# A change to a kernel

A Trainium2 kernel in Tile for eight cores. Each change is traced through the code before it is run; then its result is given, and at the end why.

## The inputs

From the reference program:

~~~python
kernel_name = 'mk_seq_postln_d1_jaxref_r4_67778f'
~~~

The reference program's inputs, by name, type and shape, before any split over the cores:

~~~text
L0_attn_x: bfloat16 [8, 512, 256]
L0_attn_Wqkv: bfloat16 [256, 768]
L0_attn_Wo: bfloat16 [256, 256]
L0_attn_bo: bfloat16 [256]
L0_ffn_ln1_w: bfloat16 [256]
L0_ffn_ln1_b: bfloat16 [256]
L0_ffn_w_qkv: bfloat16 [256, 768]
L0_ffn_w_proj: bfloat16 [256, 256]
L0_ffn_ln2_w: bfloat16 [256]
L0_ffn_ln2_b: bfloat16 [256]
L0_ffn_gate_w: bfloat16 [256, 8]
L0_ffn_gate_b: bfloat16 [8]
L0_ffn_w1: bfloat16 [8, 256, 1024]
L0_ffn_w2: bfloat16 [8, 1024, 256]
~~~

## The kernel

This version passes the check below.

~~~python
import math
import numpy as np
import concourse.bass as bass
from concourse import mybir
A = mybir.ActivationFunctionType
ALU = mybir.AluOpType
AX = mybir.AxisListType
BF = mybir.dt.bfloat16
FP = mybir.dt.float16
F32 = mybir.dt.float32
I32 = mybir.dt.int32
T, D, H, HD, E, HID = 512, 256, 16, 16, 8, 1024
NT = T // 128
CORES = ("core_a", "core_b", "hbm")
def input_shard_spec():
    return {"L0_attn_x": (CORES, None, None)}
def _tables():
    half = HD // 2
    inv = 1.0 / 10000.0 ** (np.arange(half, dtype=np.float32) / np.float32(half))
    tok = np.arange(T, dtype=np.float32).reshape(128, NT).T.reshape(-1)
    ang = tok[None, :] * inv[:, None]
    c, s = np.cos(ang), np.sin(ang)
    ct = np.concatenate([c, c], 0)
    st = np.concatenate([-s, s], 0)
    return np.concatenate([np.tile(ct, (8, 1)), np.tile(st, (8, 1))], 1).astype(np.float32)
def kernel(tc, ins, outs):
    nc = tc.nc
    p = np.arange(128)
    blk = (p[:, None] // 16 == p[None, :] // 16).astype(np.float32)
    tri = (p[:, None] < p[None, :]).astype(np.float32)
    eye = np.eye(128, dtype=np.float32)
    mask = np.stack([(p // 16) % 2 == 0, (p // 16) % 2 == 1], 1).astype(np.float32)
    rev = np.tile(E - np.arange(E, dtype=np.float32), (128, 1))
    pj = p[:, None] + 128.0 * np.arange(4)[None, :]
    rope_d = nc.inline_tensor(_tables().astype(mybir.dt.np(BF)), name="rope_d")
    mats_d = nc.inline_tensor(np.concatenate([eye, blk, tri], 1).astype(mybir.dt.np(BF)), name="mats_d")
    eyef_d = nc.inline_tensor(np.concatenate([eye, mask, rev, pj], 1).astype(np.float32), name="eyef_d")
    iota_d = nc.inline_tensor(np.concatenate([np.tile(1.0 + np.arange(T), (128, 1)), eye], 1).astype(np.float16), name="iota_d")
    EPS = 1e-5
    with tc.sbuf_pool(name="w", bufs=1) as wp, tc.sbuf_pool(name="a", bufs=1) as ap, tc.sbuf_pool(name="r", bufs=3) as rp:
        mats = wp.tile([128, 3, 128], BF, name="mats")
        nc.sync.dma_start(out=mats[:, 0:2], in_=mats_d[:, 0:256].rearrange("p (a b) -> p a b", a=2))
        x = wp.tile([128, NT, D], BF, name="x")
        xv = ins["L0_attn_x"][0].rearrange("(p t) d -> p t d", t=NT)
        nc.scalar.dma_start(out=x[:, 0:2], in_=xv[:, 0:2])
        wqkv = wp.tile([128, 2, 3 * D], BF, name="wqkv")
        wv = ins["L0_attn_Wqkv"][:, :].rearrange("(k p) n -> p k n", p=128)
        nc.sync.dma_start(out=wqkv[:, :, 0:512], in_=wv[:, :, 0:512])
        identb, blkones, trib = mats[:, 0, :], mats[:, 1, :], mats[:, 2, :]
        rope = wp.tile([128, 2, T], BF, name="rope")
        nc.scalar.dma_start(out=x[:, 2:4], in_=xv[:, 2:4])
        nc.sync.dma_start(out=rope[:], in_=rope_d[:].rearrange("p (a b) -> p a b", a=2))
        eyef = wp.tile([128, 142], F32, name="eyef")
        nc.scalar.dma_start(out=eyef[:], in_=eyef_d[:])
        identf, revc, pjc = eyef[:, 0:128], eyef[:, 130:138], eyef[:, 138:142]
        nc.sync.dma_start(out=wqkv[:, :, 512:768], in_=wv[:, :, 512:768])
        nc.sync.dma_start(out=mats[:, 2], in_=mats_d[:, 256:384])
        iotah = wp.tile([128, T + 128], FP, name="iotah")
        nc.sync.dma_start(out=iotah[:], in_=iota_d[:])
        iota, eyeh = iotah[:, 0:T], iotah[:, T:T + 128]
        wo = wp.tile([128, 2, D], BF, name="wo")
        nc.sync.dma_start(out=wo[:], in_=ins["L0_attn_Wo"][:, :].rearrange("(k p) n -> p k n", p=128))
        bo = wp.tile([1, D], BF, name="bo")
        nc.sync.dma_start(out=bo[:], in_=ins["L0_attn_bo"][:].rearrange("(o n) -> o n", o=1))
        lnrow = wp.tile([8, 128], BF, name="lnrow")
        for i, n in enumerate(("ln1_w", "ln1_b", "ln2_w", "ln2_b")):
            nc.sync.dma_start(out=lnrow[2 * i:2 * i + 2, :], in_=ins["L0_ffn_" + n][:].rearrange("(k p) -> k p", p=128))
        wqkv2 = wp.tile([128, 2, 3 * D], BF, name="wqkv2")
        nc.sync.dma_start(out=wqkv2[:], in_=ins["L0_ffn_w_qkv"][:, :].rearrange("(k p) n -> p k n", p=128))
        wpj = wp.tile([128, 2, D], BF, name="wpj")
        nc.sync.dma_start(out=wpj[:], in_=ins["L0_ffn_w_proj"][:, :].rearrange("(k p) n -> p k n", p=128))
        gw = wp.tile([128, 2, E], BF, name="gw")
        nc.sync.dma_start(out=gw[:], in_=ins["L0_ffn_gate_w"][:, :].rearrange("(k p) n -> p k n", p=128))
        gb = wp.tile([1, E], BF, name="gb")
        nc.sync.dma_start(out=gb[:], in_=ins["L0_ffn_gate_b"][:].rearrange("(o n) -> o n", o=1))
        w1 = wp.tile([128, E, 2, HID], BF, name="w1")
        w2 = wp.tile([128, E, 8, D], BF, name="w2")
        for e in range(E):
            nc.sync.dma_start(out=w1[:, e], in_=ins["L0_ffn_w1"][e].rearrange("(k p) h -> p k h", p=128))
            nc.sync.dma_start(out=w2[:, e], in_=ins["L0_ffn_w2"][e].rearrange("(k p) h -> p k h", p=128))
        nc.scalar.preload_act_table_set("natural_log_exp_and_others")
        eps = wp.tile([128, 1], F32, name="eps")
        nc.vector.memset(eps[:], 1e-6)
        mhalf = wp.tile([128, 4], F32, name="mhalf")
        nc.gpsimd.memset(mhalf[:], -0.5)
        onesr = wp.tile([1, 128], BF, name="onesr")
        nc.vector.memset(onesr[:], 1.0)
        onesb = wp.tile([128, 128], BF, name="onesb")
        nc.gpsimd.memset(onesb[:], 1.0)
        onesh = wp.tile([128, 128], FP, name="onesh")
        nc.gpsimd.memset(onesh[:], 1.0)
        onesf = wp.tile([128, 128], F32, name="onesf")
        nc.gpsimd.memset(onesf[:], 1.0)
        onesm = wp.tile([128, 128], F32, name="onesm")
        nc.gpsimd.memset(onesm[:], 1.0 / D)
        one8 = wp.tile([128, E], F32, name="one8")
        nc.gpsimd.memset(one8[:], 1.0)
        cz = wp.tile([128, E + 1], F32, name="cz")
        nc.gpsimd.memset(cz[:], 0.0)
        vaug1, vaug2 = [], []
        for h in range(2):
            v_ = wp.tile([128, 2, H, 17], BF, name=f"vaug1_{h}")
            nc.gpsimd.memset(v_[:, :, :, 16:17], 1.0)
            vaug1.append(v_)
        for h in range(2):
            v_ = wp.tile([128, 2, H, 17], FP, name=f"vaug2_{h}")
            nc.gpsimd.memset(v_[:, :, :, 16:17], 1.0)
            vaug2.append(v_)
        wsw = wp.tile([128, 2, 2, 16, 2, 8], BF, name="wsw")
        wv4 = wqkv[:, :, 0:512].rearrange("p k (s h c i) -> p k s h c i", s=2, c=2, i=8)
        def swap(m, eng):
            hs = slice(8 * m, 8 * m + 8)
            for k in range(2):
                for c in range(2):
                    eng.tensor_copy(wsw[:, k, :, hs, c, :], wv4[:, k, :, hs, 1 - c, :])
        swap(0, nc.vector)
        swap(1, nc.gpsimd)
        wsw2 = wsw[:].rearrange("p k s h c i -> p k (s h c i)")
        rsum = ap.tile([128, 2, NT, H], F32, name="rsum")
        QUADS = [(m, par) for m in range(2) for par in range(2)]
        at_cm = tc.sbuf_pool(name="at", bufs=1)
        atp = at_cm.__enter__()
        x1 = atp.tile([128, NT, D], F32, name="x1")
        x2 = ap.tile([128, NT, D], F32, name="x2")
        x3 = ap.tile([128, NT, D], F32, name="x3")
        z2h = [ap.tile([128, 2, D], FP, name=f"z2h{h}") for h in range(2)]
        lnc = ap.tile([128, 8], F32, name="lnc")
        hT = [atp.tile([128, 2, 256], FP, name=f"hT{h}") for h in range(2)]
        xT = [atp.tile([128, 2, 256], BF, name=f"xT{h}") for h in range(2)]
        O1 = [atp.tile([128, 2, D], BF, name=f"O1_{h}") for h in range(2)]
        O2 = [atp.tile([128, 2, D], FP, name=f"O2_{h}") for h in range(2)]
        KQ = [[atp.tile([128, 2, 256], BF, name=f"k1_{m}{h}") for h in range(2)] for m in range(2)]
        KT = [[KQ[m][h][:, 0] for h in range(2)] for m in range(2)]
        QT = [[[atp.tile([128, 256], BF, name=f"q1_{m}{c}{h}") for h in range(2)] for c in range(2)] for m in range(2)]
        KT2 = [[atp.tile([128, 256], FP, name=f"k2_{m}{h}") for h in range(2)] for m in range(2)]
        QT2 = [[[atp.tile([128, 256], FP, name=f"q2_{m}{c}{h}") for h in range(2)] for c in range(2)] for m in range(2)]
        x1g = ap.tile([128, NT, E], F32, name="x1g")
        gpp = ap.tile([128, 2, E], F32, name="gpp")
        cbt = ap.tile([128, E], F32, name="cbt")
        wg = ap.tile([128, 2, 2, E], FP, name="wg")
        ohb = ap.tile([128, NT, E], BF, name="ohb")
        ps_cm = tc.psum_pool(name="ps", bufs=3)
        psp = ps_cm.__enter__()
        pm_cm = tc.psum_pool(name="pm", bufs=1)
        pmp = pm_cm.__enter__()
        def misc(shape, dt=F32):
            return pmp.tile(shape, dt, tag="m", name="m", bufs=1)
        def one(tag, shape, dt=F32):
            return (psp if tag == "s" else pmp).tile(shape, dt, tag=tag, name=tag, **({} if tag == "s" else {"bufs": 1}))
        def scores(KT, QT, ai, m, par, qh, kp):
            ss = [psp.tile([128, 2, 2, 256], F32, tag="s", name="s") for _ in range(2)]
            for kk in range(2):
                for g in range(4):
                    r = slice(32 * g, 32 * g + 32)
                    nc.tensor.matmul(ss[g // 2][:, g % 2, kk, :], KT[m][kp][r, kk * 128:(kk + 1) * 128], QT[m][par][qh][r, :], start=True, stop=True)
            out = []
            for u in range(2):
                P = atp.tile([128, 2, 2, 256], BF, tag="P", name="P", bufs=20)
                nc.scalar.activation(P[:], ss[u][:], A.Exp, scale=0.25)
                out.append(P)
            return out
        def values(Ps, V, O, ai, m, par, qh):
            av = one("av", [128, 2, 4, 17])
            rec = rp.tile([128, 2, 4], F32, tag="rec", name="rec")
            Ov = O[qh][:].rearrange("p t (m g c i) -> p t m g c i", m=2, c=2, i=16)
            for tt in range(2):
                for g in range(4):
                    h = m * 8 + 2 * g + par
                    for kt in range(NT):
                        nc.tensor.matmul(av[:, tt, g, :], Ps[kt // 2][g // 2][:, g % 2, kt % 2, tt * 128:(tt + 1) * 128], V[kt // 2][:, kt % 2, h, :], start=(kt == 0), stop=(kt == NT - 1))
                if tt == 0:
                    yield
            nc.vector.reciprocal(rec[:], av[:, :, :, 16])
            for tt in range(2):
                nc.vector.tensor_tensor(Ov[:, tt, m, :, par, :], av[:, tt, :, 0:16], rec[:, tt, :].unsqueeze(2).to_broadcast([128, 4, 16]), ALU.mult)
            den = rsum[:, ai].rearrange("p t (m c g) -> p t m c g", m=2, c=2)[:, 2 * qh:2 * qh + 2, m, par, :]
            nc.vector.tensor_copy(den, av[:, :, :, 16])
            yield
        def rsqrt(outp, inp):
            nc.gpsimd.tensor_tensor(outp, inp, mhalf[:, 0:inp.shape[1]], ALU.pow)
        def stats(mv, src):
            st = rp.tile([128, 6], F32, tag="st", name="st")
            nc.vector.bn_stats(st[:], src)
            nc.vector.bn_aggr(mv, st[:])
        def norm(out, src, mv, r):
            nc.vector.tensor_scalar(out, src, mv, r, ALU.subtract, ALU.mult)
        def xtr(h, tag):
            m_ = one(tag, [128, 2, 2, 128], BF)
            for k in range(2):
                for t in range(2):
                    nc.tensor.transpose(m_[:, k, t, :], x[:, 2 * h + t, k * 128:(k + 1) * 128], identb)
            nc.vector.tensor_copy(xT[h][:].rearrange("p a b -> p (a b)"), m_[:].rearrange("p k a b -> p (k a b)"))
        def prep(m, h, ta, tb):
            pA, pB = one(ta, [128, 2, 256]), one(tb, [128, 2, 256])
            for ps, w_ in ((pA, wqkv), (pB, wsw2)):
                for s_ in range(2):
                    off = (1 - s_) * 256 + m * 128
                    for k in range(2):
                        nc.tensor.matmul(ps[:, s_, :], w_[:, k, off:off + 128], xT[h][:, k, :], start=(k == 0), stop=(k == 1))
                yield
            rc = [rope[:, i, h * 256:(h + 1) * 256].unsqueeze(1).to_broadcast([128, 2, 256]) for i in range(2)]
            sq = rp.tile([128, 2, 256], BF, tag="sq", name="sq")
            if m == 0:
                nc.scalar.activation(sq[:], pA[:], A.Square)
            tt = rp.tile([128, 2, 2, 256], BF, tag="tt", name="tt")
            nc.vector.tensor_tensor(tt[:, 1], pB[:], rc[1], ALU.mult)
            nc.vector.tensor_tensor(tt[:, 0], pA[:], rc[0], ALU.mult)
            q = rp.tile([128, 2, 256], BF, tag="q", name="q")
            nc.vector.tensor_tensor(q[:], tt[:, 0], tt[:, 1], ALU.add)
            if m == 1:
                nc.gpsimd.tensor_tensor(sq[:], q[:], q[:], ALU.mult)
            ms = misc([128, 2, 256])
            nc.tensor.matmul(ms[:].rearrange("p a b -> p (a b)"), blkones, sq[:].rearrange("p a b -> p (a b)"), start=True, stop=True)
            l = rp.tile([128, 2, 256], F32, tag="l", name="l")
            nc.scalar.activation(l[:], ms[:], A.Ln, bias=eps[:, 0:1])
            rr = rp.tile([128, 2, 256], BF, tag="rr", name="rr")
            nc.scalar.activation(rr[:], l[:], A.Exp, scale=-0.5)
            kq = KQ[m][h]
            nc.vector.tensor_tensor(kq[:], q[:], rr[:], ALU.mult)
            for par in range(2):
                nc.vector.tensor_scalar(QT[m][par][h][:], kq[:, 1], eyef[:, 128 + par:129 + par], None, ALU.mult)
            yield
        def vproj(h):
            mv_ = misc([128, 2, D])
            for t in range(2):
                for k in range(2):
                    nc.tensor.matmul(mv_[:, t, :], xT[h][:, k, t * 128:(t + 1) * 128], wqkv[:, k, 512:768], start=(k == 0), stop=(k == 1))
            nc.vector.tensor_copy(vaug1[h][:, :, :, 0:16], mv_[:].rearrange("p t (h i) -> p t h i", h=H))
        def gate_prep():
            m_ = misc([128, 8], BF)
            nc.tensor.transpose(m_[:], lnrow[:], mats[0:8, 0, 0:8])
            nc.vector.tensor_copy(lnc[:], m_[:])
            mt = misc([128, 2, 2, 128], BF)
            for k in range(2):
                for c in range(2):
                    nc.tensor.transpose(mt[:, c, k, :], wpj[:, k, c * 128:(c + 1) * 128], identb)
            wt = rp.tile([128, 2, 2, 128], F32, tag="wt", name="wt", bufs=1)
            nc.vector.tensor_copy(wt[:], mt[:])
            yield
            gp = rp.tile([128, 2, E], F32, tag="gp", name="gp", bufs=1)
            gq = rp.tile([128, 2, E], F32, tag="gq", name="gq", bufs=1)
            for k in range(2):
                nc.vector.tensor_scalar(gp[:, k, :], gw[:, k, :], lnc[:, 4 + k:5 + k], None, ALU.mult)
                nc.vector.tensor_scalar(gq[:, k, :], gw[:, k, :], lnc[:, 6 + k:7 + k], None, ALU.mult)
            mg = misc([128, 2, E])
            for k in range(2):
                nc.tensor.matmul(mg[:, 0, :], onesm[:], gp[:, k, :], start=(k == 0), stop=(k == 1))
            for k in range(2):
                nc.tensor.matmul(mg[:, 1, :], onesf[:], gq[:, k, :], start=(k == 0), stop=False)
            nc.tensor.matmul(mg[:, 1, :], onesr[:], gb[:], start=False, stop=True)
            nc.vector.tensor_copy(cbt[:], mg[:, 1, :])
            for k in range(2):
                nc.vector.tensor_tensor(gpp[:, k, :], gp[:, k, :], mg[:, 0, :], ALU.subtract)
            yield
            mw = misc([128, 2, E])
            for k in range(2):
                for c in range(2):
                    nc.tensor.matmul(mw[:, k, :], wt[:, c, k, :], gpp[:, c, :], start=(c == 0), stop=(c == 1))
            nc.vector.tensor_copy(wg[:, 0], mw[:])
            nc.vector.tensor_tensor(wg[:, 1], mw[:], wg[:, 0], ALU.subtract)
            yield
        def post1(qh):
            t0 = 2 * qh
            u = misc([128, 2, D])
            mo = one("av", [128, 2, 2, 128], BF)
            nc.tensor.matmul(u[:, 0, :], identb, x[:, t0, :], start=True, stop=False)
            nc.tensor.matmul(u[:, 0, :], onesr[:], bo[:], start=False, stop=False)
            yield
            for tt in range(2):
                for k in range(2):
                    nc.tensor.transpose(mo[:, k, tt, :], O1[qh][:, tt, k * 128:(k + 1) * 128], identb)
            oT = rp.tile([128, 2, 2, 128], BF, tag="oT", name="oT")
            nc.vector.tensor_copy(oT[:], mo[:])
            yield
            for tt in range(2):
                if tt:
                    nc.tensor.matmul(u[:, 1, :], identb, x[:, t0 + 1, :], start=True, stop=False)
                    nc.tensor.matmul(u[:, 1, :], onesr[:], bo[:], start=False, stop=False)
                for k in range(2):
                    nc.tensor.matmul(u[:, tt, :], oT[:, k, tt, :], wo[:, k, :], start=False, stop=(k == 1))
            mv = rp.tile([128, 2, 2], F32, tag="mv", name="mv")
            for tt in range(2):
                stats(mv[:, tt, :], u[:, tt, :])
            vv = rp.tile([128, 4], F32, tag="vv", name="vv")
            rs = rp.tile([128, 4], F32, tag="rs", name="rs")
            nc.gpsimd.tensor_scalar(vv[:, 0:2], mv[:, :, 1], 1.0 + EPS, EPS * EPS, ALU.mult, ALU.add)
            rsqrt(rs[:, 0:2], vv[:, 0:2])
            nc.gpsimd.tensor_scalar(vv[:, 2:4], mv[:, :, 1], EPS, None, ALU.add)
            rsqrt(rs[:, 2:4], vv[:, 2:4])
            z = rp.tile([128, 2, D], FP, tag="z", name="z")
            for tt in range(2):
                norm(z[:, tt, :], u[:, tt, :], mv[:, tt, 0:1], rs[:, tt:tt + 1])
            yield
            mz = one("av", [128, 2, 2, 128], FP)
            for tt in range(2):
                for k in range(2):
                    nc.tensor.transpose(mz[:, k, tt, :], z[:, tt, k * 128:(k + 1) * 128], eyeh)
            for k in range(2):
                nc.vector.tensor_scalar(hT[qh][:, k, :], mz[:, k].rearrange("p a b -> p (a b)"), lnc[:, k:k + 1], lnc[:, 2 + k:3 + k], ALU.mult, ALU.add)
            for tt in range(2):
                norm(x1[:, t0 + tt, :], u[:, tt, :], mv[:, tt, 0:1], rs[:, 2 + tt:3 + tt])
            yield
            for m in range(2):
                ps = one("av" if m == 0 else "m", [128, 2, 256])
                for s_ in range(2):
                    off = (1 - s_) * 256 + m * 128
                    for k in range(2):
                        nc.tensor.matmul(ps[:, s_, :], wqkv2[:, k, off:off + 128], hT[qh][:, k, :], start=(k == 0), stop=(k == 1))
                nc.vector.tensor_copy(KT2[m][qh][:], ps[:, 0, :])
                for par in range(2):
                    nc.vector.tensor_scalar(QT2[m][par][qh][:], ps[:, 1, :], eyef[:, 128 + par:129 + par], None, ALU.mult)
                yield
            mv_ = misc([128, 2, D])
            for tt in range(2):
                for k in range(2):
                    nc.tensor.matmul(mv_[:, tt, :], hT[qh][:, k, tt * 128:(tt + 1) * 128], wqkv2[:, k, 512:768], start=(k == 0), stop=(k == 1))
            nc.vector.tensor_copy(vaug2[qh][:, :, :, 0:16], mv_[:].rearrange("p t (h i) -> p t h i", h=H))
            yield
        def x1gate(qh):
            t0 = 2 * qh
            mx_ = misc([128, 2, 2, 128])
            for tt in range(2):
                for k in range(2):
                    nc.tensor.transpose(mx_[:, k, tt, :], x1[:, t0 + tt, k * 128:(k + 1) * 128], identf)
            xf = rp.tile([128, 2, 2, 128], F32, tag="xf", name="xf", bufs=1)
            nc.vector.tensor_copy(xf[:], mx_[:])
            yield
            ml = misc([128, 2, E])
            for tt in range(2):
                for k in range(2):
                    nc.tensor.matmul(ml[:, tt, :], xf[:, k, tt, :], gpp[:, k, :], start=(k == 0), stop=(k == 1))
            nc.vector.tensor_copy(x1g[:, t0:t0 + 2, :], ml[:])
            yield
        def post2(qh):
            t0 = 2 * qh
            mo = misc([128, 2, 2, 128], FP)
            for tt in range(2):
                for k in range(2):
                    nc.tensor.transpose(mo[:, k, tt, :], O2[qh][:, tt, k * 128:(k + 1) * 128], eyeh)
            oT = rp.tile([128, 2, 2, 128], FP, tag="oT2", name="oT2")
            nc.vector.tensor_copy(oT[:], mo[:])
            yield
            u = misc([128, 2, D])
            for tt in range(2):
                for k in range(2):
                    nc.tensor.matmul(u[:, tt, :], oT[:, k, tt, :], wpj[:, k, :], start=(k == 0), stop=(k == 1))
            lp = one("av", [128, 2, E])
            for tt in range(2):
                for i, (k, c) in enumerate(((0, 0), (1, 0), (0, 1), (1, 1))):
                    nc.tensor.matmul(lp[:, tt, :], oT[:, k, tt, :], wg[:, c, k, :], start=(i == 0), stop=(i == 3))
            mv = rp.tile([128, 2, 2], F32, tag="mv", name="mv")
            for tt in range(2):
                nc.vector.tensor_tensor(x2[:, t0 + tt, :], u[:, tt, :], x1[:, t0 + tt, :], ALU.add)
                stats(mv[:, tt, :], x2[:, t0 + tt, :])
            vv = rp.tile([128, 4], F32, tag="vv", name="vv")
            nc.gpsimd.tensor_scalar(vv[:, 0:2], mv[:, :, 1], EPS, None, ALU.add)
            rs = rp.tile([128, 4], F32, tag="rs", name="rs")
            rsqrt(rs[:, 0:2], vv[:, 0:2])
            l1 = rp.tile([128, 2, E], F32, tag="l1", name="l1")
            nc.vector.tensor_tensor(l1[:], lp[:], x1g[:, t0:t0 + 2, :], ALU.add)
            lg = rp.tile([128, 2, E], F32, tag="lg", name="lg")
            for tt in range(2):
                nc.vector.scalar_tensor_tensor(lg[:, tt, :], l1[:, tt, :], rs[:, tt:tt + 1], cbt[:], ALU.mult, ALU.add)
            mx = rp.tile([128, 2], F32, tag="mx", name="mx")
            nc.vector.tensor_reduce(mx[:], lg[:], AX.X, ALU.max)
            oh = rp.tile([128, 2, E], F32, tag="oh", name="oh")
            for tt in range(2):
                nc.vector.scalar_tensor_tensor(oh[:, tt, :], lg[:, tt, :], mx[:, tt:tt + 1], revc, ALU.is_ge, ALU.mult)
            mi = rp.tile([128, 2], F32, tag="mi", name="mi")
            nc.vector.tensor_reduce(mi[:], oh[:], AX.X, ALU.max)
            nc.vector.tensor_tensor(ohb[:, t0:t0 + 2, :], revc.unsqueeze(1).to_broadcast([128, 2, E]), mi[:].unsqueeze(2).to_broadcast([128, 2, E]), ALU.is_equal)
            nc.gpsimd.tensor_tensor(x3[:, t0:t0 + 2, :], x2[:, t0:t0 + 2, :], x1[:, t0:t0 + 2, :], ALU.add)
            for tt in range(2):
                norm(z2h[qh][:, tt, :], x2[:, t0 + tt, :], mv[:, tt, 0:1], rs[:, tt:tt + 1])
            yield
        ET = mybir.EngineType
        ms_cm = tc.manual_schedule(engines={ET.PE})
        ms_cm.__enter__()
        Ps = {}
        U = [(0, m, par, qh) for qh in range(2) for m, par in QUADS] + [(1, m, par, qh) for qh in range(2) for m, par in QUADS]
        order = [(0, 0), (1, 0), (0, 1), (1, 1), (2, 0), (3, 0), (2, 1), (3, 1)]
        order += [(u, k) for u in range(4, 8) for k in range(2)]
        order += [(u, 0) for u in range(8, 12)] + [(u, 1) for u in range(8, 12)]
        order += [(u, k) for u in range(12, 16) for k in range(2)]
        def pair(n):
            u, kp = order[n]
            ai, m, par, qh = U[u]
            Ps.setdefault(u, []).append(scores((KT, KT2)[ai], (QT, QT2)[ai], ai, m, par, qh, kp))
        AVG = {}
        def av(u):
            if u not in AVG:
                ai, m, par, qh = U[u]
                AVG[u] = values(Ps[u], (vaug1, vaug2)[ai], (O1, O2)[ai], ai, m, par, qh)
            return AVG[u]
        def step(g, n=1):
            for _ in range(n):
                next(g, None)
        xtr(0, "m")
        p00, p01 = prep(0, 0, "s", "s"), prep(0, 1, "s", "av")
        step(p00, 2)
        xtr(1, "av")
        step(p00)
        step(p01, 3)
        p10, p11, gp = prep(1, 0, "m", "av"), prep(1, 1, "m", "av"), gate_prep()
        c0, c1 = post1(0), post1(1)
        g0, g1, d0, d1 = x1gate(0), x1gate(1), post2(0), post2(1)
        fill = {
            0: [(p10, 2)], 1: [(p10, 1)], 2: [(p11, 2)], 3: [(p11, 1)],
            4: [vproj], 5: [vproj, (gp, 1)], 6: [0, 0], 7: [1, 1, (gp, 1)],
            8: [2, 2, 3, 3], 9: [(c0, 2)], 10: [(c0, 1)], 11: [4, 4],
            12: [(c0, 1)], 13: [5, 5, (c0, 1)], 14: [(c0, 1), (gp, 1)], 15: [6, 6, (c1, 1)],
            16: [7, 7], 17: [(c1, 1)], 18: [(c1, 1)], 19: [(c0, 1), (c1, 2)],
            20: [(c1, 1)], 21: [(c1, 1)], 22: [8, 8, (g0, 1)], 23: [9, 9, (g0, 1)],
            24: [10, 10, 11, 11], 25: [(g1, 1)], 26: [(d0, 1), (g1, 1)], 27: [12, 12], 28: [(d0, 1)], 29: [13, 13],
            30: [], 31: [14, 14, 15, 15, (d1, 2)],
        }
        vh = [0, 1]
        for n in range(32):
            pair(n)
            for f in fill[n]:
                if f is vproj:
                    vproj(vh.pop(0))
                elif isinstance(f, int):
                    step(av(f))
                else:
                    step(*f)
        mc = misc([128, NT + 1, E])
        nc.tensor.matmul(mc[:, 0, :], trib, ohb[:, 0, :], start=True, stop=True)
        nc.tensor.matmul(mc[:, 1:5, :], onesb[:], ohb[:, 0:1, :].to_broadcast([128, 4, E]), start=True, stop=False)
        nc.tensor.matmul(mc[:, 2:5, :], onesb[:], ohb[:, 1:2, :].to_broadcast([128, 3, E]), start=False, stop=False)
        nc.tensor.matmul(mc[:, 1, :], trib, ohb[:, 1, :], start=False, stop=False)
        nc.tensor.matmul(mc[:, 3:5, :], onesb[:], ohb[:, 2:3, :].to_broadcast([128, 2, E]), start=False, stop=False)
        nc.tensor.matmul(mc[:, 4, :], onesb[:], ohb[:, 3, :], start=False, stop=False)
        nc.tensor.matmul(mc[:, 2, :], trib, ohb[:, 2, :], start=False, stop=False)
        nc.tensor.matmul(mc[:, 3, :], trib, ohb[:, 3, :], start=False, stop=True)
        ms_cm.__exit__(None, None, None)
        cnt = ap.tile([1, E], I32, name="cnt")
        nc.vector.tensor_scalar(cnt[:], mc[0:1, NT, :], 1.0, None, ALU.max)
        posE = ap.tile([128, NT, E], F32, name="posE")
        nc.vector.scalar_tensor_tensor(posE[:], mc[:, 0:NT, :], 1.0, ohb[:], ALU.add, ALU.mult)
        nc.vector.tensor_copy(cz[:, 1:E + 1], mc[:, NT, :])
        pm_cm.__exit__(None, None, None)
        ps_cm.__exit__(None, None, None)
        at_cm.__exit__(None, None, None)
        mo_cm = tc.sbuf_pool(name="mo", bufs=1)
        mop = mo_cm.__enter__()
        def counts(eng, et):
            return nc.values_load_multi_w_load_instructions(cnt[0:1, :], engines=[et], min_val=1, max_val=T)[1]
        def shapes(eng, vals, dims, o=0):
            rs_ = [eng.shape_register(o + i) for i in range(E)]
            for i in range(0, E, 4):
                eng.move_shape(rs_[i:i + 4], [dims(v) for v in vals[i:i + 4]])
            return rs_
        srP = shapes(nc.tensor, counts(nc.tensor, ET.PE), lambda v: [(1, v)])
        srA = shapes(nc.scalar, counts(nc.scalar, ET.Activation), lambda v: [(1, v), (T, 2)])
        cv = counts(nc.vector, ET.DVE)
        srV = shapes(nc.vector, cv, lambda v: [(1, v)])
        ys = mop.tile([128, 2, 2 * T], BF, name="ys")
        yts = [mop.tile([128, 2, T], BF, name=f"yt{i}") for i in range(2)]
        for i in range(2):
            nc.gpsimd.memset(yts[i][:], 0.0)
        obs = [mop.tile([128, 2, D], BF, name=f"ob{h}") for h in range(2)]
        PT = mop.tile([128, NT, T], BF, name="PT")
        p2_cm = tc.psum_pool(name="p2", bufs=1)
        pp = p2_cm.__enter__()
        er_cm = tc.sbuf_pool(name="er", bufs=2)
        er = er_cm.__enter__()
        hbs, xss, Pes = {}, {}, {}
        def onehot(e):
            Pe = er.tile([128, NT, T], BF, tag="Pe", name="Pe", bufs=3)
            for t in range(NT):
                nc.vector.tensor_scalar(Pe[:, t, :].shape_from_register(srV[e]), iota.shape_from_register(srV[e]), posE[:, t, e:e + 1], None, ALU.is_equal)
            Pes[e] = Pe
        def dispatch(e):
            xs = er.tile([128, 2, T], BF, tag="xs", name="xs")
            for k in range(2):
                xp = pp.tile([128, T], F32, tag="xp", name="xp", bufs=2)
                for t in range(NT):
                    nc.tensor.matmul(xp[:].shape_from_register(srP[e]), z2h[t // 2][:, t % 2, k * 128:(k + 1) * 128], Pes[e][:, t, :].shape_from_register(srP[e]), start=(t == 0), stop=(t == NT - 1))
                nc.vector.tensor_scalar(xs[:, k, :].shape_from_register(srV[e]), xp[:].shape_from_register(srV[e]), lnc[:, 4 + k:5 + k], lnc[:, 6 + k:7 + k], ALU.mult, ALU.add)
            xss[e] = xs
        def up(e):
            hb = er.tile([128, 8, T], BF, tag="hb", name="hb")
            for mp in range(4):
                hp = pp.tile([128, 2, T], F32, tag="hp", name="hp", bufs=2)
                for mi_ in range(2):
                    mt = 2 * mp + mi_
                    for k in range(2):
                        nc.tensor.matmul(hp[:, mi_, :].shape_from_register(srP[e]), w1[:, e, k, mt * 128:(mt + 1) * 128], xss[e][:, k, :].shape_from_register(srP[e]), start=(k == 0), stop=(k == 1))
                nc.scalar.activation(hb[:, 2 * mp:2 * mp + 2, :].shape_from_register(srA[e]), hp[:].shape_from_register(srA[e]), A.Gelu_apprx_tanh)
            hbs[e] = hb
        def down(e):
            for d in range(2):
                yp = pp.tile([128, T], F32, tag="yp", name="yp", bufs=2)
                for kh in range(8):
                    nc.tensor.matmul(yp[:].shape_from_register(srP[e]), w2[:, e, kh, d * 128:(d + 1) * 128], hbs[e][:, kh, :].shape_from_register(srP[e]), start=(kh == 0), stop=(kh == 7))
                nc.vector.tensor_copy(yts[e % 2][:, d, :].shape_from_register(srV[e]), yp[:].shape_from_register(srV[e]))
            nc.vector.tensor_copy(ys[:, :, bass.ds(bases[e], T)], yts[e % 2][:])
        onehot(0)
        dispatch(0)
        onehot(1)
        up(0)
        dispatch(1)
        onehot(2)
        base = ap.tile([128, E], F32, name="base")
        nc.vector.tensor_tensor_scan(base[:], one8[:], cz[:, 0:E], 0.0, ALU.mult, ALU.add)
        basei = ap.tile([1, E], I32, name="basei")
        nc.vector.tensor_copy(basei[:], base[0:1, :])
        bm1 = ap.tile([128, E], F32, name="bm1")
        nc.vector.tensor_scalar(bm1[:], base[:], -1.0, None, ALU.add)
        bases = nc.values_load_multi_w_load_instructions(basei[0:1, :], engines=[ET.DVE], min_val=0, max_val=T)[1]
        up(1)
        down(0)
        dispatch(2)
        onehot(3)
        sl8 = mop.tile([128, NT, E], F32, name="sl8")
        nc.vector.tensor_tensor(sl8[:], posE[:], bm1[:].unsqueeze(1).to_broadcast([128, NT, E]), ALU.add)
        nc.vector.tensor_tensor(sl8[:], sl8[:], ohb[:], ALU.mult)
        slot = mop.tile([128, NT], F32, name="slot")
        nc.vector.tensor_reduce(slot[:], sl8[:], AX.X, ALU.add)
        dg = mop.tile([128, NT, 128], FP, name="dg")
        for t in range(NT):
            nc.vector.tensor_scalar(dg[:, t, :], eyeh, slot[:, t:t + 1], None, ALU.mult)
        mb = pp.tile([128, T], F32, tag="xp", name="xp", bufs=2)
        nc.tensor.matmul(mb[:], onesh[:], dg[:].rearrange("p a b -> p (a b)"), start=True, stop=True)
        slb = mop.tile([128, T], FP, name="slb")
        nc.vector.tensor_copy(slb[:], mb[:])
        for j in range(NT):
            nc.vector.tensor_scalar(PT[:, j, :], slb[:], pjc[:, j:j + 1], None, ALU.is_equal)
        for e in range(2, E):
            up(e)
            if e + 1 < E:
                dispatch(e + 1)
                if e + 2 < E:
                    onehot(e + 2)
            down(e - 1)
        down(E - 1)
        er_cm.__exit__(None, None, None)
        p2_cm.__exit__(None, None, None)
        p3_cm = tc.psum_pool(name="p3", bufs=2)
        pp = p3_cm.__enter__()
        ev = [mop.tile([128, 8, 2 * D], BF, name=f"ev{h}") for h in range(2)]
        yy = [mop.tile([128, D], BF, name=f"yy{j}") for j in range(NT)]
        for j in range(NT):
            y = pp.tile([128, 2, 128], BF, tag="c", name="c")
            for d in range(2):
                nc.tensor.transpose(y[:, d, :], ys[:, d, j * 128:(j + 1) * 128], identb)
            nc.vector.tensor_copy(yy[j][:], y[:].rearrange("p a b -> p (a b)"))
        def combine(hf):
            c = pp.tile([128, 2, D], F32, tag="cc", name="cc")
            for tt in range(2):
                t = hf * 2 + tt
                for j in range(NT):
                    nc.tensor.matmul(c[:, tt, :], PT[:, j, t * 128:(t + 1) * 128], yy[j][:], start=(j == 0), stop=(j == NT - 1))
            u = rp.tile([128, 2, D], F32, tag="uf", name="uf", bufs=2)
            nc.vector.tensor_tensor(u[:], c[:], x3[:, 2 * hf:2 * hf + 2, :], ALU.add)
            mv = rp.tile([128, 2, 2], F32, tag="mv", name="mv")
            for tt in range(2):
                stats(mv[:, tt, :], u[:, tt, :])
            vv = rp.tile([128, 4], F32, tag="vv", name="vv")
            nc.gpsimd.tensor_scalar(vv[:, 0:2], mv[:, :, 1], EPS, None, ALU.add)
            rs = rp.tile([128, 4], F32, tag="rs", name="rs")
            rsqrt(rs[:, 0:2], vv[:, 0:2])
            for tt in range(2):
                norm(obs[hf][:, tt, :], u[:, tt, :], mv[:, tt, 0:1], rs[:, tt:tt + 1])
        ov = outs[0].rearrange("r (p t) d -> p r (t d)", t=NT)
        G8 = [list(range(8))]
        with tc.collective(replica_groups=G8, shared_outs=[ev[0][:], ev[1][:]], sems=2) as cc:
            incs = []
            for hf in range(2):
                combine(hf)
                incs.append(cc.remote_dma_broadcast_einops(ev[hf][:], obs[hf][:].rearrange("p t d -> p (t d)"), remote_sem=cc.sems[hf], repeat="R p f -> S p R f"))
            for hf in range(2):
                cc.wait_inc(cc.sems[hf], 16, acquire=[ev[hf][:]])
        for hf in range(2):
            for g in range(4):
                (nc.sync if g % 2 else nc.scalar).dma_start(out=ov[:, 2 * g:2 * g + 2, 512 * hf:512 * hf + 512], in_=ev[hf][:, 2 * g:2 * g + 2, :])
        p3_cm.__exit__(None, None, None)
        mo_cm.__exit__(None, None, None)
~~~

## The check

Each version is built for the chip and then run in the instruction-level simulator with its race detector on. The run must end, and the outputs must be finite and agree with the reference within bounds. A version can fail by a data race, a semaphore race, a deadlock, NaN or inf, wrong values, a read of memory that it has not written, or a refusal by the build. The simulator fills memory that was never written with NaN and refuses most reads of bytes that still belong to an earlier tile. Tile gives a tile its slot at its first write; tiles of one tag take their slots in the order in which the code first writes them, while other ready work may be reordered; a deadlock over slots is found when the kernel is built.

## Change 1, to the kernel above

~~~diff
--- before.py
+++ after.py
@@ -60,8 +60,8 @@
         iota, eyeh = iotah[:, 0:T], iotah[:, T:T + 128]
         wo = wp.tile([128, 2, D], BF, name="wo")
         nc.sync.dma_start(out=wo[:], in_=ins["L0_attn_Wo"][:, :].rearrange("(k p) n -> p k n", p=128))
-        bo = wp.tile([1, D], BF, name="bo")
-        nc.sync.dma_start(out=bo[:], in_=ins["L0_attn_bo"][:].rearrange("(o n) -> o n", o=1))
+        bo = wp.tile([128, D], BF, name="bo")
+        nc.sync.dma_start(out=bo[:], in_=ins["L0_attn_bo"][:].rearrange("(o n) -> o n", o=1).to_broadcast([128, D]))
         lnrow = wp.tile([8, 128], BF, name="lnrow")
         for i, n in enumerate(("ln1_w", "ln1_b", "ln2_w", "ln2_b")):
             nc.sync.dma_start(out=lnrow[2 * i:2 * i + 2, :], in_=ins["L0_ffn_" + n][:].rearrange("(k p) -> k p", p=128))
@@ -113,8 +113,10 @@
             for k in range(2):
                 for c in range(2):
                     eng.tensor_copy(wsw[:, k, :, hs, c, :], wv4[:, k, :, hs, 1 - c, :])
+        xb = wp.tile([128, NT, D], FP, name="xb")
         swap(0, nc.vector)
         swap(1, nc.gpsimd)
+        nc.gpsimd.tensor_tensor(xb[:], x[:], bo[:].unsqueeze(1).to_broadcast([128, NT, D]), ALU.add)
         wsw2 = wsw[:].rearrange("p k s h c i -> p k (s h c i)")
         rsum = ap.tile([128, 2, NT, H], F32, name="rsum")
         QUADS = [(m, par) for m in range(2) for par in range(2)]
@@ -245,6 +247,7 @@
             mg = misc([128, 2, E])
             for k in range(2):
                 nc.tensor.matmul(mg[:, 0, :], onesm[:], gp[:, k, :], start=(k == 0), stop=(k == 1))
+            yield
             for k in range(2):
                 nc.tensor.matmul(mg[:, 1, :], onesf[:], gq[:, k, :], start=(k == 0), stop=False)
             nc.tensor.matmul(mg[:, 1, :], onesr[:], gb[:], start=False, stop=True)
@@ -256,16 +259,24 @@
             for k in range(2):
                 for c in range(2):
                     nc.tensor.matmul(mw[:, k, :], wt[:, c, k, :], gpp[:, c, :], start=(c == 0), stop=(c == 1))
+                if k == 0:
+                    yield
             nc.vector.tensor_copy(wg[:, 0], mw[:])
             nc.vector.tensor_tensor(wg[:, 1], mw[:], wg[:, 0], ALU.subtract)
             yield
+        def vproj2(qh, tag):
+            mv_ = one(tag, [128, 2, D])
+            for tt in range(2):
+                for k in range(2):
+                    nc.tensor.matmul(mv_[:, tt, :], hT[qh][:, k, tt * 128:(tt + 1) * 128], wqkv2[:, k, 512:768], start=(k == 0), stop=(k == 1))
+            nc.vector.tensor_copy(vaug2[qh][:, :, :, 0:16], mv_[:].rearrange("p t (h i) -> p t h i", h=H))
         def post1(qh):
             t0 = 2 * qh
+            ta = "m" if qh == 0 else "av"
             u = misc([128, 2, D])
+            nc.tensor.matmul(u[:].rearrange("p a b -> p (a b)"), eyeh, xb[:, t0:t0 + 2, :].rearrange("p a b -> p (a b)"), start=True, stop=False)
+            yield
             mo = one("av", [128, 2, 2, 128], BF)
-            nc.tensor.matmul(u[:, 0, :], identb, x[:, t0, :], start=True, stop=False)
-            nc.tensor.matmul(u[:, 0, :], onesr[:], bo[:], start=False, stop=False)
-            yield
             for tt in range(2):
                 for k in range(2):
                     nc.tensor.transpose(mo[:, k, tt, :], O1[qh][:, tt, k * 128:(k + 1) * 128], identb)
@@ -273,11 +284,8 @@
             nc.vector.tensor_copy(oT[:], mo[:])
             yield
             for tt in range(2):
-                if tt:
-                    nc.tensor.matmul(u[:, 1, :], identb, x[:, t0 + 1, :], start=True, stop=False)
-                    nc.tensor.matmul(u[:, 1, :], onesr[:], bo[:], start=False, stop=False)
-                for k in range(2):
-                    nc.tensor.matmul(u[:, tt, :], oT[:, k, tt, :], wo[:, k, :], start=False, stop=(k == 1))
+                for k in range(2):
+                    nc.tensor.matmul(u[:, tt, :], oT[:, k, tt, :], wo[:, k, :], start=False, stop=(tt == 1 and k == 1))
             mv = rp.tile([128, 2, 2], F32, tag="mv", name="mv")
             for tt in range(2):
                 stats(mv[:, tt, :], u[:, tt, :])
@@ -290,18 +298,18 @@
             z = rp.tile([128, 2, D], FP, tag="z", name="z")
             for tt in range(2):
                 norm(z[:, tt, :], u[:, tt, :], mv[:, tt, 0:1], rs[:, tt:tt + 1])
-            yield
-            mz = one("av", [128, 2, 2, 128], FP)
+            for tt in range(2):
+                norm(x1[:, t0 + tt, :], u[:, tt, :], mv[:, tt, 0:1], rs[:, 2 + tt:3 + tt])
+            yield
+            mz = one(ta, [128, 2, 2, 128], FP)
             for tt in range(2):
                 for k in range(2):
                     nc.tensor.transpose(mz[:, k, tt, :], z[:, tt, k * 128:(k + 1) * 128], eyeh)
             for k in range(2):
                 nc.vector.tensor_scalar(hT[qh][:, k, :], mz[:, k].rearrange("p a b -> p (a b)"), lnc[:, k:k + 1], lnc[:, 2 + k:3 + k], ALU.mult, ALU.add)
-            for tt in range(2):
-                norm(x1[:, t0 + tt, :], u[:, tt, :], mv[:, tt, 0:1], rs[:, 2 + tt:3 + tt])
             yield
             for m in range(2):
-                ps = one("av" if m == 0 else "m", [128, 2, 256])
+                ps = one("m" if m == 0 else ta, [128, 2, 256])
                 for s_ in range(2):
                     off = (1 - s_) * 256 + m * 128
                     for k in range(2):
@@ -310,18 +318,17 @@
                 for par in range(2):
                     nc.vector.tensor_scalar(QT2[m][par][qh][:], ps[:, 1, :], eyef[:, 128 + par:129 + par], None, ALU.mult)
                 yield
-            mv_ = misc([128, 2, D])
-            for tt in range(2):
-                for k in range(2):
-                    nc.tensor.matmul(mv_[:, tt, :], hT[qh][:, k, tt * 128:(tt + 1) * 128], wqkv2[:, k, 512:768], start=(k == 0), stop=(k == 1))
-            nc.vector.tensor_copy(vaug2[qh][:, :, :, 0:16], mv_[:].rearrange("p t (h i) -> p t h i", h=H))
-            yield
+            if qh == 1:
+                vproj2(1, "m")
+                yield
         def x1gate(qh):
             t0 = 2 * qh
             mx_ = misc([128, 2, 2, 128])
             for tt in range(2):
                 for k in range(2):
                     nc.tensor.transpose(mx_[:, k, tt, :], x1[:, t0 + tt, k * 128:(k + 1) * 128], identf)
+                if tt == 0:
+                    yield
             xf = rp.tile([128, 2, 2, 128], F32, tag="xf", name="xf", bufs=1)
             nc.vector.tensor_copy(xf[:], mx_[:])
             yield
@@ -329,6 +336,8 @@
             for tt in range(2):
                 for k in range(2):
                     nc.tensor.matmul(ml[:, tt, :], xf[:, k, tt, :], gpp[:, k, :], start=(k == 0), stop=(k == 1))
+                if tt == 0:
+                    yield
             nc.vector.tensor_copy(x1g[:, t0:t0 + 2, :], ml[:])
             yield
         def post2(qh):
@@ -405,13 +414,13 @@
         c0, c1 = post1(0), post1(1)
         g0, g1, d0, d1 = x1gate(0), x1gate(1), post2(0), post2(1)
         fill = {
-            0: [(p10, 2)], 1: [(p10, 1)], 2: [(p11, 2)], 3: [(p11, 1)],
-            4: [vproj], 5: [vproj, (gp, 1)], 6: [0, 0], 7: [1, 1, (gp, 1)],
-            8: [2, 2, 3, 3], 9: [(c0, 2)], 10: [(c0, 1)], 11: [4, 4],
-            12: [(c0, 1)], 13: [5, 5, (c0, 1)], 14: [(c0, 1), (gp, 1)], 15: [6, 6, (c1, 1)],
-            16: [7, 7], 17: [(c1, 1)], 18: [(c1, 1)], 19: [(c0, 1), (c1, 2)],
-            20: [(c1, 1)], 21: [(c1, 1)], 22: [8, 8, (g0, 1)], 23: [9, 9, (g0, 1)],
-            24: [10, 10, 11, 11], 25: [(g1, 1)], 26: [(d0, 1), (g1, 1)], 27: [12, 12], 28: [(d0, 1)], 29: [13, 13],
+            0: [(p10, 1)], 1: [(p10, 1)], 2: [(p10, 1), (p11, 1)], 3: [(p11, 1)],
+            4: [(p11, 1), vproj], 5: [vproj, (gp, 1)], 6: [0, 0, (gp, 1)], 7: [1, 1, (gp, 1)],
+            8: [2, 2, (gp, 1)], 9: [3, 3, (gp, 1)], 10: [(c0, 2)], 11: [(c0, 1)],
+            12: [4, 4], 13: [5, 5, (c0, 1)], 14: [(c0, 1), 6], 15: [(c0, 1), 6],
+            16: [(c1, 1), 7, 7], 17: [(c1, 1)], 18: [(c1, 1), "v0"], 19: [(c1, 2)],
+            20: [(c1, 1)], 21: [(c1, 1), (g0, 1)], 22: [8, 8, (g0, 1)], 23: [9, 9, (g0, 1)],
+            24: [10, 10, (g0, 1)], 25: [11, 11, (g1, 1)], 26: [(d0, 1), (g1, 1)], 27: [(d0, 1)], 28: [12, 12, (g1, 1)], 29: [13, 13, (g1, 1)],
             30: [], 31: [14, 14, 15, 15, (d1, 2)],
         }
         vh = [0, 1]
@@ -420,6 +429,8 @@
             for f in fill[n]:
                 if f is vproj:
                     vproj(vh.pop(0))
+                elif f == "v0":
+                    vproj2(0, "av")
                 elif isinstance(f, int):
                     step(av(f))
                 else:
~~~

### Trace

1. The hunks in the diff's order.
   - `bo` becomes [128, D] and is loaded through a broadcast DMA.
   - `xb` (FP, [128, NT, D]) is added; GpSimd writes it as x + bo.
   - `gate_prep` gains a yield inside `mg` (tag m) and one inside `mw` (tag m).
   - `vproj2(qh, tag)` is split out of `post1`.
   - `post1` seeds `u` (tag m) with one 512-column matmul of `eyeh` and `xb`, drops the `identb`/`onesr` seeds, writes `x1` earlier, and takes `mz` and `ps` from `ta` or m.
   - `x1gate` gains a yield inside `mx_` and one inside `ml` (both tag m).
   - `fill` is rewritten, and the loop gets a "v0" branch.

2. Operands of `xb`. GpSimd reads `x` and `bo` in SBUF and writes SBUF, so PSUM is not touched. `bo` now covers 128 partitions, so the broadcast over t is along a free dimension, and a DMA source may repeat. All of x is loaded by `x[:, 0:2]` and `x[:, 2:4]`. The bytes are written under these names before the read, and Tile supplies the semaphores.

3. The seed. `u[:].rearrange("p a b -> p (a b)")` is 512 fp32, one 2 KiB bank, start=True once. The later `u[:, tt, :]` matmuls have start=False and add where the bits are set. The old code restarted at tt=1; the new one needs no second start. Both operands are FP. The accumulation is sound.

4. Space. PSUM: s is 3 slots of 4096 B = 6 banks, m and av one bank each, 8 in all. SBUF with `xb` (2048 B) comes close to the limit, so it is added up.
   - w: 91584 B. This counts w1 and w2 at 65536, the qkv weights at 6144, vaug at 4352, `xb` and `wsw` at 2048 each, and the rest.
   - a: 11392 B.
   - r: 39976 B.
   - at: 26624 + P 20·2048 = 67584 B.
   - Total: 210536 B, against about 208 KiB = 212992 B.
   - The later phase replaces at by mo 34960 + er 32768 = 67728 B, giving 210680 B.
   - Padding of small tiles adds some hundreds of bytes. The sum still fits.

5. Does any m or av tile stay open across a yield while another tile of the same tag is first written? `misc` and `one` give bufs=1 to both tags, and `tc.manual_schedule(engines={ET.PE})` fixes TensorE's order as written. The fills are therefore run by hand.
   - Fills 0 to 4: p10 writes pA (m), pB (av), then `ms` (m) at fill 2 after the DVE reads of pA. p11 then does the same over fills 2, 3 and 4. Pair 4 needs only KT[1][0], and pair 6 comes after p11 ends in fill 4. Then `vproj` uses m. No overlap.
   - Fill 5: `vproj`, then gp's first step, with `m_` and `mt` both read out before its yield.

6. The two new `gate_prep` yields. Fill 6 opens `mg` after av(0); fill 7 runs av(1), on tag av, and finishes `mg`. Fill 8 opens `mw`, and fill 9 finishes it after av(3). No m tile comes between them. The second start=True in `mg` and in `mw` clears the bank's bits when the first group is already complete, so the values stay. This closes.

7. `post1(0)`.
   - Fill 10 takes two steps: `u` (m), then `mo` (av), after av(3) ended in fill 9 and completed O1[0].
   - Fill 11 finishes `u`, and both `z` and `x1` are read from it there.
   - Fill 13 writes `mz` (ta = m).
   - Fill 14 writes ps for m=0 (m), then opens av(6).
   - Fill 15 steps c0 while av(6) is open, and that step's ps for m=1 is ta = m, not av. av(6) then finishes.
   - The choice of `ta` closes this place. Pair 16 follows, with KT2 and QT2 for qh=0 ready.

8. `post1(1)`.
   - Fill 16 opens `u` (m), and av(7) uses av.
   - Fill 17 writes `mo` (av).
   - Fill 18 finishes `u`, and "v0" uses av after `oT` has read `mo`.
   - Fill 19 writes `mz` (av) and ps m=0 (m).
   - Fill 20 writes ps m=1 (av).
   - Fill 21 runs `vproj2(1, "m")`.
   - av(8) in fill 22 finds both `vaug2` halves written, and pairs 20 and 22 find KT2[0][1] and KT2[1][1]. No fault here.

9. `x1gate(0)`. Fill 21 opens `mx_` after `vproj2`; fill 22 runs av(8) and finishes `mx_`. Fill 23 opens `ml`, fill 24 finishes it. Only av tiles come between. Sound.

10. `x1gate(1)`. Fill 25 is `[11, 11, (g1, 1)]`, so g1 writes the tt=0 transposes into `mx_` and stops at the new `if tt == 0: yield`. Fill 26 is `[(d0, 1), (g1, 1)]`, so d0 comes first. The first step of `post2(0)` is `mo = misc([128, 2, 2, 128], FP)` followed by four transposes into it. The diff leaves that body alone, so `mo` has tag m, the tag of the open `mx_`.

11. Can `mo` get the slot? m has one slot. `mx_` is released only after all its accessors: the tt=1 transposes and `nc.vector.tensor_copy(xf[:], mx_[:])`. Those transposes are issued by g1's second step, which follows d0's transposes on TensorE. So `mo`'s first write waits for the release of `mx_`, which waits for TensorE instructions queued behind that same write. The manual schedule does not let the scheduler pull the tt=1 transposes forward. Previously g1's first step ran through the `xf` copy before d0 began, so the order was harmless. Now there is a cycle, on every schedule.

12. The remaining places. In fill 27 d0 takes `u` (m) and `lp` (av), with `mx_` finished by then if the cycle were absent. Fills 28 and 29 open and finish g1's `ml` around av(12) and av(13), both on av. In fill 31 d1 comes after av(15). The P tag has 20 slots, that is 10 pairs: pair 26 needs slots back, which av(8) frees in fill 22, and by pair 29 av(8) to av(11) have all run (fills 22 to 25). No second cycle appears.

13. Weighing. Operands, space, accumulation flags and the other fills close. The one fault is the m slot at fill 26, which is certain and found while the kernel is built, before any value is computed. The forecast is a deadlock over slots.

Verdict before the run: it deadlocks (chance of passing: 3 in 100).

### Result

The version deadlocked.

~~~text
concourse.bass_interp.DeadlockException: Deadlock detected!
Tile m_1376 (needed by I-1377, InstMatmult from kernel.py::348) is waiting for a slot of tag 'm' (without tag= or offset=, a tile's tag is its name) of pool 'pm' (bufs=1); all of that tag's slots are held by m_1359.
If the tiles on a line above must be live at the same time, raise bufs= for their tag or give some of them another tag.
Core 0, ins I-1378, InstMatmult from kernel.py::348 deadlocked waiting for instruction I-1377, InstMatmult from kernel.py::348 to start in instruction I-1378
Core 0, ins I-1379, InstMatmult from kernel.py::348 deadlocked waiting for instruction I-1377, InstMatmult from kernel.py::348 to start in instruction I-1379
Core 0, ins I-1382, InstTensorCopy from kernel.py::350 deadlocked waiting for instruction I-1378, InstMatmult from kernel.py::348 to complete in instruction I-1382
Core 0, ins I-1382, InstTensorCopy from kernel.py::350 deadlocked waiting for instruction I-1380, InstMatmult from kernel.py::348 to complete in instruction I-1382
Core 0, ins I-1382, InstTensorCopy from kernel.py::350 deadlocked waiting for instruction I-1379, InstMatmult 
~~~

## Trying a fix

Steps 10 and 11 found it: `m_1376`, needed by I-1377 at line 348, is `mo` of `post2(0)`; `m_1359` is the open `mx_` of `x1gate(1)`. In fill 26, g1 must finish `mx_` before d0 starts. The message's end is cut.

~~~diff
--- before.py
+++ after.py
@@ -421,5 +421,5 @@
             16: [(c1, 1), 7, 7], 17: [(c1, 1)], 18: [(c1, 1), "v0"], 19: [(c1, 2)],
             20: [(c1, 1)], 21: [(c1, 1), (g0, 1)], 22: [8, 8, (g0, 1)], 23: [9, 9, (g0, 1)],
-            24: [10, 10, (g0, 1)], 25: [11, 11, (g1, 1)], 26: [(d0, 1), (g1, 1)], 27: [(d0, 1)], 28: [12, 12, (g1, 1)], 29: [13, 13, (g1, 1)],
+            24: [10, 10, (g0, 1)], 25: [11, 11, (g1, 1)], 26: [(g1, 1), (d0, 1)], 27: [(d0, 1)], 28: [12, 12, (g1, 1)], 29: [13, 13, (g1, 1)],
             30: [], 31: [14, 14, 15, 15, (d1, 2)],
         }
~~~

With g1 first, the remaining transposes and the `xf` copy precede `mo`, so the one m slot frees. `O2[0]` is complete after fill 25, and g1 opens `ml` only in fill 28, after d0's `u`. No tile or byte is added. The remaining risk is a value fault that the build failure hid, chiefly the fp16 rounding of `xb` changing a close expert choice. Chance of passing: 81 in 100.

The patched version passed the check.

The pass confirms that finishing `mx_` before `mo` is first written removes the slot cycle, and that no value fault lay behind it within the check's bounds, which answers the forecast's worry about `xb`. It does not measure the rounding itself, and the patched version was not run on a chip. The patch cures the fault and keeps each hunk. It gives up only d0's place ahead of g1 in fill 26.

## Why change 1 failed

The rule is the one that step 11 uses: tag m has one slot, since `misc` passes `bufs=1`, and the slot comes free only after the last accessor of its tile. A yield between the first and the last write therefore keeps the slot closed to whatever the fills run in the gap.

Before the change `x1gate` had no yield there. The old fill 26 could put d0 before g1 because g1's first step already reached the `xf` copy.

On a chip. The build stops while the instructions are being ordered, so no program exists and nothing reaches a chip.

The trace in hindsight. Step 11 decided it, on the fill order set out in step 10. Recounted, the byte totals 210536 and 210680 and the fill traces hold.

Step 5 is false in "Pair 4 needs only KT[1][0]": pair 4 also reads QT[1][0][0], which p10 writes by its end in fill 2, so its conclusion stands.

Step 4's "Padding of small tiles adds some hundreds of bytes" is given without a count. The patched version keeps `xb` and every tile size, so its pass settles that the space suffices. For the simulator it also settles the `eyeh` seed, the shared tags of `post1` and step 12's later fills, which it runs as traced.

To carry over. When a yield is added between the first and last write of a tile whose tag has one slot, under a manual TensorE order, list every step that can run in the gap and check that none first-writes another tile of that tag, including in generators that the change leaves alone. The same holds where the tile's last reader waits for TensorE work that is queued after the gap. With more slots, the cycle needs open tiles of this kind in all of them.
